# Filler matmuls on TensorE through the ramp-up and drain steps of the attention pipeline in phase 1

A Trainium2 kernel in raw Bass, reviewed for correctness before it was run.

## The reference

~~~python
import numpy as np
import jax
import jax.numpy as jnp
def _softmax(x, axis=-1):
    return jax.nn.softmax(x, axis=axis)
def _gelu(x):
    return jax.nn.gelu(x, approximate=True)
def _silu(x):
    return jax.nn.silu(x)
def _sigmoid(x):
    return jax.nn.sigmoid(x)
def _layernorm(x, axis=-1, eps=1e-05):
    m = jnp.mean(x, axis=axis, keepdims=True)
    v = jnp.var(x, axis=axis, keepdims=True)
    return (x - m) / jnp.sqrt(v + eps)
def _scatter_add(tgt, idx, src, axis=0):
    return tgt.at[idx].add(src)
def _segment_sum(src, seg, n):
    return jax.ops.segment_sum(src, seg, n)
kernel_name = 'mk_flamingo_gated_d1_seqx_r4_e060ec'
def setup_inputs(seed: int=0):
    np.random.seed(seed)
    _w = jnp.asarray
    def _rec_inputs():
        import jax
        import jax.numpy as jnp
        _rk = jax.random.key(seed)
        x = 7.22e-05 + 1 * jax.random.normal(jax.random.fold_in(_rk, 1), (32, 128, 512), jnp.float32)
        _lenS = 128 - jax.random.randint(jax.random.fold_in(_rk, 7), (32,), 0, max(1, 128 // 4) + 1, jnp.int32)
        _lenS2 = 128 - jax.random.randint(jax.random.fold_in(_rk, 8), (32,), 0, max(1, 128 // 4) + 1, jnp.int32)
        _ctx_512P = jax.random.normal(jax.random.fold_in(_rk, 11), (32, 16, 128), jnp.float32)
        _ctx_512c = jax.random.dirichlet(jax.random.fold_in(_rk, 511), 0.3 * jnp.ones((16,), jnp.float32), (32, 128))
        _ctx_512t = jnp.einsum('bsk,bkd->bsd', _ctx_512c, _ctx_512P)
        _ctx_512t = _ctx_512t * jax.lax.rsqrt(jnp.mean(jnp.square(_ctx_512t)) + 1e-12) * 0.953939
        ctx_512 = -0.000514642 + 1.00011 * (_ctx_512t + 0.3 * jax.random.normal(jax.random.fold_in(_rk, 611), (32, 128, 128), jnp.float32))
        _g = jax.random.normal(jax.random.fold_in(_rk, 9001), (2, 1), jnp.float32)
        _g = jnp.sign(_g) * jnp.maximum(jnp.abs(_g), 1.0) + (_g == 0) * 1.0
        g_xattn = _g[0]
        g_ffn = _g[1]
        return (x, ctx_512, g_xattn, g_ffn)
    x, ctx_512, g_xattn, g_ffn = _rec_inputs()
    def _L0_xattn_setup():
        import jax, jax.numpy as jnp
        import numpy as np
        import math
        NUM_Q_HEADS = 32
        NUM_KV_HEADS = 8
        key = jax.random.key(seed)
        k1, k2, k3 = jax.random.split(key, 3)
        B, S, E = (2, 512, 512)
        kv_E = NUM_KV_HEADS * (E // NUM_Q_HEADS)
        q = jax.random.normal(k1, (B, S, E), dtype=jnp.float32)
        k = jax.random.normal(k2, (B, S, kv_E), dtype=jnp.float32)
        v = jax.random.normal(k3, (B, S, kv_E), dtype=jnp.float32)
        return {'q': q, 'k': k, 'v': v}
    _L0_xattn_all = _L0_xattn_setup()
    _L0_xattn_in = {k: v for k, v in _L0_xattn_all.items() if k in ()}
    del _L0_xattn_all
    def _L0_ffn_setup():
        import jax, jax.numpy as jnp
        import numpy as np
        D = 512
        H_TOTAL = 2048
        E = 8
        K = 2
        HE = H_TOTAL // E
        B, S = (2, 512)
        key = jax.random.key(seed)
        ks = jax.random.split(key, 8)
        scale_up = 1.0 / np.sqrt(D)
        scale_dn = 1.0 / np.sqrt(HE)
        return {'x': jax.random.normal(ks[0], (B, S, D), dtype=jnp.float32), 'Wg1': jax.random.normal(ks[1], (E, D), dtype=jnp.float32) * 0.02, 'Wg2': jax.random.normal(ks[2], (E, E), dtype=jnp.float32) * 0.2, 'Wup': jax.random.uniform(ks[3], (E, HE, D), dtype=jnp.float32, minval=-scale_up, maxval=scale_up), 'bup': jax.random.uniform(ks[4], (E, HE), dtype=jnp.float32, minval=-scale_up, maxval=scale_up), 'Wdown': jax.random.uniform(ks[5], (E, D, HE), dtype=jnp.float32, minval=-scale_dn, maxval=scale_dn), 'bdown': jax.random.uniform(ks[6], (E, D), dtype=jnp.float32, minval=-scale_dn, maxval=scale_dn)}
    _L0_ffn_all = _L0_ffn_setup()
    _L0_ffn_in = {k: v for k, v in _L0_ffn_all.items() if k in ('Wg1', 'Wg2', 'Wup', 'bup', 'Wdown', 'bdown')}
    del _L0_ffn_all
    return {'x': x, 'ctx_512': ctx_512, 'g_xattn': g_xattn, 'g_ffn': g_ffn, 'L0_ffn_Wg1': _L0_ffn_in['Wg1'], 'L0_ffn_Wg2': _L0_ffn_in['Wg2'], 'L0_ffn_Wup': _L0_ffn_in['Wup'], 'L0_ffn_bup': _L0_ffn_in['bup'], 'L0_ffn_Wdown': _L0_ffn_in['Wdown'], 'L0_ffn_bdown': _L0_ffn_in['bdown']}
def reference(x, ctx_512, g_xattn, g_ffn, L0_ffn_Wg1, L0_ffn_Wg2, L0_ffn_Wup, L0_ffn_bup, L0_ffn_Wdown, L0_ffn_bdown):
    import jax
    import jax.numpy as jnp
    def _L0_xattn_ref(q, k, v):
        import jax, jax.numpy as jnp
        import numpy as np
        import math
        NUM_Q_HEADS = 32
        NUM_KV_HEADS = 8
        B, S, E = q.shape
        H, KV = (NUM_Q_HEADS, NUM_KV_HEADS)
        D = E // H
        G = H // KV
        scale = math.sqrt(D)
        qh = q.reshape(B, S, KV, G, D).transpose(0, 2, 3, 1, 4)
        kh = k.reshape(B, S, KV, D).transpose(0, 2, 1, 3)
        vh = v.reshape(B, S, KV, D).transpose(0, 2, 1, 3)
        scores = jnp.einsum('bkgsd,bktd->bkgst', qh, kh) / scale
        weights = jax.nn.softmax(scores, axis=-1)
        out = jnp.einsum('bkgst,bktd->bkgsd', weights, vh)
        return out.transpose(0, 3, 1, 2, 4).reshape(B, S, E)
    def _L0_ffn_ref(x, Wg1, Wg2, Wup, bup, Wdown, bdown):
        import jax, jax.numpy as jnp
        import numpy as np
        D = 512
        H_TOTAL = 2048
        E = 8
        K = 2
        HE = H_TOTAL // E
        B, S = (2, 512)
        Bd, Sd, Dd = x.shape
        T = Bd * Sd
        xt = x.reshape(T, Dd)
        logits = jnp.tanh(xt @ Wg1.T) @ Wg2.T
        _, top_idx = jax.lax.top_k(logits, K)
        top_logits = jnp.take_along_axis(logits, top_idx, axis=1)
        top_scores = jax.nn.softmax(top_logits.astype(jnp.float32), axis=1).astype(logits.dtype)
        rows = jnp.arange(T)[:, None]
        scores = jnp.zeros_like(logits).at[rows, top_idx].set(top_scores)
        up = jnp.einsum('td,ehd->teh', xt, Wup) + bup
        h = jax.nn.silu(up)
        down = jnp.einsum('teh,eoh->teo', h, Wdown) + bdown
        out = jnp.einsum('te,teo->to', scores, down)
        return out.reshape(Bd, Sd, Dd)
    x = x + jnp.tanh(g_xattn[0]) * _L0_xattn_ref(_layernorm(x, axis=-1), ctx_512, ctx_512)
    x = x + jnp.tanh(g_ffn[0]) * _L0_ffn_ref(_layernorm(x, axis=-1), L0_ffn_Wg1, L0_ffn_Wg2, L0_ffn_Wup, L0_ffn_bup, L0_ffn_Wdown, L0_ffn_bdown)
    return x
_drawn_inputs = setup_inputs
def setup_inputs(seed=0):
    import zlib
    import numpy as np
    out = dict(_drawn_inputs(seed))
    spreads = {}
    factors = {'L0_ffn_bup': 8.0, 'L0_ffn_bdown': 2.874}
    for name, (base, spread) in spreads.items():
        noise = np.random.default_rng([zlib.crc32(name.encode()), seed]).standard_normal(out[name].shape)
        drawn = base * np.exp(spread * noise) if base else spread * noise
        out[name] = jnp.asarray(drawn.astype(out[name].dtype))
    for name, factor in factors.items():
        out[name] = (out[name] * factor).astype(out[name].dtype)
    return out
~~~

## The kernel before

This version passed the check below.

Parts that the change does not touch are left out, as marked.

~~~python
import concourse.bass as bass
from concourse import mybir
from contextlib import ExitStack
F32 = mybir.dt.float32
F32R = mybir.dt.float32r
BF16 = mybir.dt.bfloat16
I32 = mybir.dt.int32
U32 = mybir.dt.uint32
ALU = mybir.AluOpType
ACT = mybir.ActivationFunctionType
X_AXIS = mybir.AxisListType.X
P = 128
B, S, D = 32, 128, 512
KV, G, HD = 8, 4, 16
H = KV * G
E, HE = 8, 256
DC, HC = D // P, HE // P
PAIRS = KV // 2
ROWS32 = 2 * HD
HALF = G * P
NA = 21
NB = B - NA
SPLIT = ((0, NA), (NA, NB))
REGION = tuple(P + n * S for _, n in SPLIT)
NTILES = tuple(2 * n + E - 1 for _, n in SPLIT)
TILE0 = (0, NTILES[0])
TILES = sum(NTILES)
ROWS = tuple(E * n for n in REGION)
WCHUNK = 512
WCOLS = E * (DC * HE + HC * D)
DOWN0 = E * DC * HE
EPS = 1e-5
TAB0 = 30
O_LOAD, O_NORM, O_S, O_ST, O_OUT, O_GATE, O_ROUTE, O_SLOT = range(8)
STEPS = B + O_SLOT
LOOP0 = 12
YRING = 3
RRING = 4
MIX0 = NTILES[0] + 9
RING = 4
def valid(b, n=B):
    return not isinstance(b, int) or 0 <= b < n
def wait(eng, sem, value):
    if not isinstance(value, int) or value > 0:
        eng.wait_ge(sem, value)
def pipeline(eng, step, steps, first, last, unroll):
    for s in range(first):
        step(s, s % unroll)
    with eng.Fori(0, (last - first) // unroll) as i:
        for u in range(unroll):
            step(i * unroll + (first + u), (first + u) % unroll)
    for s in range(last, steps):
        step(s, s % unroll)
def tile_pipeline(eng, step):
    for s in range(TILES + 4):
        step(s, s % 16, s == 0)
def split_at(b):
    return isinstance(b, int) and b >= NA
def part_of(t):
    return 1 if isinstance(t, int) and t >= NTILES[0] else 0
def mixed_at(s):
    return [m for m in range(NA) if isinstance(s, int) and MIX0 + m * (TILES + 2 - MIX0) // (NA - 1) == s]
def block_kernel(nc, x_d, ctx_d, gx_d, gf_d, wg1_d, wg2_d, w_d, bup_d, bdn_d, out_d):
    slots_d = [nc.dram_tensor(f"slots{i}", (ROWS[i], D), F32, kind="Internal").ap() for i in range(2)]
    y_d = [nc.dram_tensor(f"expert_out{i}", (NTILES[i] * P, D), F32, kind="Internal").ap() for i in range(2)]
    x2_d = nc.dram_tensor("x2_scratch", (B, S, D), F32, kind="Internal").ap()
    top = ExitStack()
    with top:
        def sb(name, shape, dt, stack=top):
            return stack.enter_context(nc.sbuf_tensor(name, shape, dt))
        def sem(name):
            return top.enter_context(nc.semaphore(name))
        slot_all = sb("slot_all", [P, 2 * B], F32)
        gap_all = sb("gap_all", [P, B], F32)
        run = [sb(f"run{i}", [P, E], F32) for i in range(2)]
        ebase = [sb(f"ebase{i}", [P, E], F32) for i in range(2)]
        tick = sb("tick", [P, 1], F32)
        tock = sb("tock", [P, 3], F32)
        ident_f = sb("ident_f", [P, P], F32)
        iota_t = sb("iota_t", [P, NTILES[0]], F32)
        e_diff = sb("e_diff", [P, E * E], F32)
        gates = sb("gates", [P, 2], F32)
        gates_raw = sb("gates_raw", [P, 2], F32)
        p12 = ExitStack()
        w_hi = sb("w_hi", [P, WCOLS], F32R, p12)
        w_lo = sb("w_lo", [P, WCOLS], F32R, p12)
        z_s = [sb(f"z_s{i}", [P, D], F32, p12) for i in range(RING)]
        count = sb("count", [P, E], F32, p12)
        ntile = sb("ntile", [P, E], F32, p12)
        tend = sb("tend", [P, E], F32, p12)
        row0 = sb("row0", [P, E], F32, p12)
        past = sb("past", [P, NTILES[0] * E], F32, p12)
        pastw = sb("pastw", [P, NTILES[0] * E], F32, p12)
        tile_e = sb("tile_e", [P, NTILES[0]], F32, p12)
        tile_r = sb("tile_r", [P, NTILES[0]], F32, p12)
        tab_e = sb("tab_e", [P, TILES], I32, p12)
        tab_r = sb("tab_r", [P, TILES], I32, p12)
        upto = sb("upto", [P, E * E], F32, p12)
        upton = sb("upton", [P, E * E], F32, p12)
        live = sb("live", [P, NTILES[0]], F32, p12)
        drop = sb("drop", [P, E + 1], F32, p12)
        shift = sb("shift", [P, 2 * NA], F32, p12)
        p1 = ExitStack()
        wst = sb("wst", [P, WCHUNK], F32, p1)
# ... lines 105 to 121 left out
        pick = [sb(f"pick{i}", [P, P], BF16, p1) for i in range(2)]
        ident_b = sb("ident_b", [P, P], BF16, p1)
        before = sb("before", [P, P], BF16, p1)
        ones_b = sb("ones_b", [P, P], BF16, p1)
# ... lines 126 to 175 left out
        s_ps = top.enter_context(nc.psum_tensor("s_ps", [P, 2 * HALF], F32))
        st_ps = top.enter_context(nc.psum_tensor("st_ps", [P, 2 * HALF], F32))
        bank_q, bank_a, bank_b, bank_c = (top.enter_context(nc.psum_tensor(f"bank_{n}", [P, 512], F32)) for n in "qabc")
        bank = [s_ps[:, 0:512], s_ps[:, 512:1024], st_ps[:, 0:512], st_ps[:, 512:1024],
                bank_q[:, :], bank_a[:, :], bank_b[:, :], bank_c[:, :]]
        const_ready = sem("const_ready")
        const_dma = sem("const_dma")
# ... lines 183 to 190 left out
        qt_done, kt_done, qt_copied, kt_copied = sem("qt_done"), sem("kt_done"), sem("qt_copied"), sem("kt_copied")
        s_done, max_done = sem("s_done"), sem("max_done")
        nm_hi, nm_lo, nmt_done, nmt_copied = sem("nm_hi"), sem("nm_lo"), sem("nmt_done"), sem("nmt_copied")
        st_done = [sem(f"st_done{i}") for i in range(2)]
        exp_done = [sem(f"exp_done{i}") for i in range(2)]
        pv_done, o_copied, on_done = sem("pv_done"), sem("o_copied"), sem("on_done")
        rden_done, att_done, res_done = (sem(n) for n in ("rden_done", "att_done", "res_done"))
        res_stored = [sem(f"res_stored{i}") for i in range(2)]
# ... lines 199 to 234 left out
        def _(sp):
            def step(s, u):
                b, p = s - O_LOAD, (u - O_LOAD) % 2
                if valid(b):
# ... lines 239 to 242 left out
                    sp.dma_start(c_in[p][:, :], ctx_d[bass.ds(b, 1), :, :].rearrange("a s d -> (a s) d")).then_inc(c_loaded[p], 16)
                b, p = s - O_OUT, (u - O_OUT) % 2
                if valid(b):
                    wait(sp, z_done, b - 1)
# ... lines 247 to 249 left out
                if valid(b):
                    wait(sp, w_lo_done, b)
                    sp.dma_start(wst[:, :], w_d[bass.ds(b, 1), :, :].rearrange("a p n -> (a p) n")).then_inc(w_loaded, 16)
                if isinstance(s, int) and s == 2:
                    sp.wait_ge(const_ready, 24)
                    for i in range(2):
# ... lines 256 to 286 left out
            def tile_step(s, u, fresh):
                t, p = s - 4, u % 2
                if valid(t, TILES):
                    part = part_of(t)
                    sp.wait_ge(y_done, t + 1)
                    sp.dma_start(y_d[part][bass.ds((t - TILE0[part]) * P, P), :], y_sb[p][:, :]).then_inc(y_stored[p], 16)
                if isinstance(s, int) and s >= 40 and s < 40 + RRING:
                    if s == 40:
                        sp.wait_ge(scatter_over, 1)
# ... lines 296 to 322 left out
        def _(pool):
# ... lines 324 to 327 left out
            g.memset(ident_f[:, :], 0.0).then_inc(const_ready, 1)
            g.memset(ident_b[:, :], 0.0).then_inc(const_ready, 1)
            g.memset(before[:, :], 0.0).then_inc(const_ready, 1)
            g.memset(ones_b[:, :], 1.0).then_inc(const_ready, 1)
# ... lines 332 to 339 left out
            for i in range(2):
                g.iota(ebase[i][:, :], [[REGION[i], E]], base=P, channel_multiplier=0,
                       allow_small_or_imprecise_dtypes=True).then_inc(const_ready, 1)
                g.iota(run[i][:, :], [[REGION[i], E]], base=P, channel_multiplier=0,
                       allow_small_or_imprecise_dtypes=True).then_inc(const_ready, 1)
            g.iota(iota_t[:, :], [[1, NTILES[0]]], base=0, channel_multiplier=0,
                   allow_small_or_imprecise_dtypes=True).then_inc(const_ready, 1)
            g.iota(e_diff[:, :], [[-1, E], [1, E]], base=0, channel_multiplier=0,
                   allow_small_or_imprecise_dtypes=True).then_inc(const_ready, 1)
            pool.wait_ge(const_ready, 20)
            for m in (ident_f, ident_b):
                g.affine_select(out=m[:, :], in_=m[:, :], compare_op=ALU.not_equal, fill=1.0, base=0,
                                pattern=[[-1, P]], channel_multiplier=1).then_inc(const_ready, 1)
# ... lines 353 to 363 left out
            def step(s, u):
                b0 = s - O_LOAD
                b1 = s - O_NORM
                b5, p5_, q5 = s - O_GATE, (u - O_GATE) % 2, (u - O_GATE) % RING
                b7, q7 = s - O_SLOT, (u - O_SLOT) % RING
                if valid(b1):
                    pool.wait_ge(w_hi_done, b1 + 1)
                    g.tensor_tensor(w_lo[:, bass.ds(b1 * WCHUNK, WCHUNK)], wst[:, :],
                                    w_hi[:, bass.ds(b1 * WCHUNK, WCHUNK)].bitcast(F32),
                                    ALU.subtract).then_inc(w_lo_done, 1)
                if valid(b5):
# ... lines 375 to 430 left out
        def _(act):
# ... lines 432 to 440 left out
            def step(s, u):
                b1, p1_, r1 = s - O_NORM, (u - O_NORM) % 2, (u - O_NORM) % RING
                b3, p3_ = s - O_ST, (u - O_ST) % 2
                b4 = s - O_OUT
                b5 = s - O_GATE
                b6 = s - O_ROUTE
# ... lines 447 to 453 left out
                def o_out(b, grp):
                    act.wait_ge(pv_done, 2 * b + grp + 1)
                    wait(act, on_done, 2 * b + grp)
                    a.activation(o_sb[:, :], bank_a[:, :], ACT.Copy).then_inc(o_copied, 1)
                if valid(b4):
                    exps(b4, 1, 0)
# ... lines 460 to 467 left out
                if valid(b4):
                    exps(b4, 1, 1)
                    o_out(b4, 0)
                if valid(b1):
                    act.wait_ge(c_loaded[p1_], ring2(b1, p1_))
                    wait(act, pv_done, 2 * (b1 - 3))
                    a.activation(v_aug[r1][:, :].rearrange("p (k c) -> p k c", c=32)[:, :, 0:HD],
                                 c_in[p1_][:, :].rearrange("p (k d) -> p k d", d=HD), ACT.Copy,
                                 scale=gates[:, 0:1]).then_inc(v_done, 1)
                if valid(b3):
                    exps(b3, 0, 0)
                if valid(b1):
                    act.wait_ge(kt_done, b1 + 1)
                    wait(act, st_done[1], 2 * (b1 - 4) + 2)
                    for i in range(2):
                        a.activation(k_t[r1][:, i * P:(i + 1) * P], bank_c[:, 0:P], ACT.Copy,
                                     scale=parity[:, i:i + 1]).then_inc(kt_copied, 1)
                    act.wait_ge(qt_done, b1 + 1)
                    a.activation(q_t[r1][:, :], bank_q[:, :], ACT.Copy).then_inc(qt_copied, 1)
                if valid(b4):
# ... lines 488 to 490 left out
                if valid(b5):
                    if isinstance(b5, int) and b5 == 0:
                        act.wait_ge(pads_done, 32)
                    act.wait_ge(zt_done, b5 + 1)
# ... lines 495 to 507 left out
            def tile_step(s, u, fresh):
# ... lines 509 to 514 left out
                if valid(t, TILES):
# ... lines 516 to 518 left out
                    if t + RING < TILES:
                        n, part = t + RING, part_of(t + RING)
                        if n == NTILES[0]:
                            act.wait_ge(tab_done[1], 1)
                            act.wait_ge(scatter_over, 1)
                        row = act.value_load(tab_r[0:1, n:n + 1], min_val=0, max_val=ROWS[part] - P)
                        act.dma_start(z_s[n % RING][:, :], slots_d[part][bass.ds(row, P), :]
                                      ).then_inc(tile_loaded[n % RING], 16)
                t, p = s - 2, (u - 2) % 2
# ... lines 528 to 539 left out
        def _(dve):
# ... lines 541 to 567 left out
            def then(ins):
                step_of(ins)
                dve.wait_ge(tab_step, link[0])
            def tables(part, n):
                first, nb = SPLIT[part]
                nt, t0 = NTILES[part], TILE0[part]
                cols = slice(2 * first, 2 * (first + nb))
                ov = past[:, 0:E * nb].rearrange("p (e i) -> p e i", e=E)
# ... lines 576 to 579 left out
                if n == 0:
                    dve.wait_ge(run_done, first + nb)
                    step_of(v.tensor_tensor(count[:, :], run[part][:, :], ebase[part][:, :], ALU.subtract))
                    then(v.tensor_scalar(upto[:, :], e_diff[:, :], 0.0, None, ALU.is_le))
                if n == 1:
# ... lines 585 to 593 left out
                if n == 4:
                    then(v.tensor_reduce(tend[:, :], un, X_AXIS, ALU.add))
                    then(v.scalar_tensor_tensor(row0[:, :], tend[:, :], float(-P), run[part][:, :], ALU.mult, ALU.add))
                if n == 5:
                    step_of(v.tensor_copy(drop[:, 0:1], row0[:, 0:1]))
# ... lines 599 to 612 left out
                if n == 11:
                    v.scalar_tensor_tensor(tab_r[:, t0:t0 + nt], tile_r[:, 0:nt], row0[:, 0:1], live[:, 0:nt], ALU.add,
                                           ALU.mult).then_inc(tab_done[part], 1)
                    v.tensor_scalar(tab_e[:, t0:t0 + nt], tile_e[:, 0:nt], float(E - 1), None,
                                    ALU.min).then_inc(tab_done[part], 1)
                if n == 12:
                    dve.wait_ge(slotall_done, first + nb)
                    then(v.tensor_tensor(bv, slot_all[:, cols].unsqueeze(2).to_broadcast([P, 2 * nb, E]),
                                         ebase[part][:, :].unsqueeze(1).to_broadcast([P, 2 * nb, E]), ALU.is_ge))
                if n == 13:
                    then(v.tensor_tensor(bv, bv, drop[:, 0:E].unsqueeze(1).to_broadcast([P, 2 * nb, E]), ALU.mult))
# ... lines 624 to 639 left out
            def step(s, u):
                b0, p0_ = s - O_LOAD, (u - O_LOAD) % 2
                b1, p1_ = s - O_NORM, (u - O_NORM) % 2
                b2, p2_ = s - O_S, (u - O_S) % 2
                b3, p3_ = s - O_ST, (u - O_ST) % 2
                b4, q4 = s - O_OUT, (u - O_OUT) % RING
                b5, p5_, q5 = s - O_GATE, (u - O_GATE) % 2, (u - O_GATE) % RING
                b6, p6_ = s - O_ROUTE, (u - O_ROUTE) % 2
                b7, p7_, q7 = s - O_SLOT, (u - O_SLOT) % 2, (u - O_SLOT) % RING
                def maxima(j):
                    half, i = j // 2, j % 2
                    dve.wait_ge(s_done, 4 * b2 + j + 1)
                    out = (nmax[p2_][:, :].rearrange("s (g k) -> s g k", g=G)[:, 2 * i:2 * i + 2, 4 * half:4 * half + 4]
                           .rearrange("s g (r c) -> s r g c", r=2))
                    v.tensor_reduce(out, s_ps[:, :].rearrange("s (r g c t) -> s r g c t", r=2, g=2, c=2),
                                    X_AXIS, ALU.max, negate=True).then_inc(max_done, 1)
                if valid(b3):
                    hi, lo = (nm_parts[:, :].rearrange("s (n c) -> s n c", c=HD)[:, :, j:j + 1] for j in range(2))
                    src = nmax[p3_][:, :].unsqueeze(2)
                    dve.wait_ge(max_done, 4 * b3 + 4)
                    wait(dve, nmt_done, b3)
                    v.tensor_copy(hi, src).then_inc(nm_hi, 1)
                    dve.wait_ge(nm_hi, b3 + 1)
                    v.tensor_tensor(lo, src, hi, ALU.subtract).then_inc(nm_lo, 1)
                if valid(b2):
                    maxima(0)
                if valid(b5):
# ... lines 667 to 670 left out
                if valid(b5):
                    attend(b5, q5, 1)
                if valid(b2):
                    maxima(1)
                if valid(b1):
                    dve.wait_ge(n_rs, b1 + 1)
                    wait(dve, qt_done, b1)
                    v.tensor_scalar(q_perm[:, :].rearrange("s (g k d) -> s k g d", g=G, d=HD),
                                    x_in[p1_][:, :].rearrange("s (k g d) -> s k g d", g=G, d=HD),
# ... lines 680 to 693 left out
                if valid(b6):
                    dve.wait_ge(lg2_done, b6 + 1)
                    v.tensor_copy(lg_sb[p6_][:, :], bank_c[:, 0:E]).then_inc(lg_copied, 1)
                if valid(b2):
                    maxima(2)
                if valid(b7):
# ... lines 700 to 722 left out
                if valid(b6):
# ... lines 724 to 726 left out
                    v.max_index(idx8[:, :], top8[:, :], lg_sb[p6_][:, :]).then_inc(idx_done, 1)
                if valid(b2):
                    maxima(3)
                if valid(b0):
# ... lines 731 to 739 left out
                if valid(b6):
# ... lines 741 to 743 left out
                    v.tensor_scalar(m2[p6_][:, :], e_diff[:, 0:E], idxf[:, 1:2], None,
                                    ALU.is_equal).then_inc(masks_done, 1)
                if isinstance(s, int) and s >= TAB0:
                    for n in range(3 * (s - TAB0), min(3 * (s - TAB0) + 3, 15)):
                        tables(0, n)
# ... lines 749 to 757 left out
                    dve.wait_ge(tab_done[1], 2)
                if valid(s - 2, TILES):
                    expert[s - 2] = expert_of(dve, s - 2)
                t, p = s - 3, (u - 3) % 2
                if valid(t, TILES):
                    dve.wait_ge(hh_done, t + 1)
                    wait(dve, dn_done, t - 1)
                    v.tensor_tensor(hl[p][:, :], bank[4 + p][:, 0:HE], hh[p][:, :].bitcast(F32),
                                    ALU.subtract).then_inc(hl_done, 1)
                t, p = s - 1, (u - 1) % 2
                if valid(t, TILES):
                    dve.wait_ge(zh_done, t + 1)
                    wait(dve, up_done, t - 1)
                    v.tensor_tensor(zl[p][:, :], bank[p][:, :], zh[p][:, :].bitcast(F32),
                                    ALU.subtract).then_inc(zl_done, 1)
                t, p = s - 2, (u - 2) % 2
                if valid(t, TILES):
                    if t == 0:
                        dve.wait_ge(bup_loaded, 16)
                    dve.wait_ge(up_done, t + 1)
                    wait(dve, tanh_done, t - 1)
                    v.tensor_tensor(u_sb[p][:, :], bank[2 + p][:, 0:HE], bup[:, bass.ds(expert[t] * HE, HE)],
                                    ALU.add).then_inc(u_done, 1)
                t, p = s - 4, u % 2
                if valid(t, TILES):
                    if t == 0:
                        dve.wait_ge(bdn_loaded, 16)
                    dve.wait_ge(dn_done, t + 1)
                    wait(dve, y_stored[p], ring2(t - 2, p))
                    v.scalar_tensor_tensor(y_sb[p][:, :], bank[6 + p][:, :], 0.5, bdn[:, bass.ds(expert[t] * D, D)],
                                           ALU.mult, ALU.add).then_inc(y_done, 1)
                t, p = s - 2, (u - 2) % 2
                if valid(t, TILES):
                    dve.wait_ge(tanh_done, t + 1)
                    wait(dve, ht_done, t - 1)
                    v.scalar_tensor_tensor(t_sb[p][:, :], t_sb[p][:, :], 1.0, u_sb[p][:, :], ALU.add,
                                           ALU.mult).then_inc(h_done, 1)
                if s == 6:
                    tables(0, 15)
                if 8 <= s < 12:
                    weights_of_choices(s - 8)
                if 14 <= s < 30:
                    tables(1, s - 14)
                for m in mixed_at(s - 1):
                    dve.wait_ge(scaled, m + 1)
                    dve.wait_ge(y1_loaded[m % YRING], 16 * (m // YRING + 1))
                    v.scalar_tensor_tensor(y1[m % YRING][:, :], y1[m % YRING][:, :], coef[0][:, m:m + 1],
                                           y2[m % YRING][:, :], ALU.mult, ALU.add).then_inc(mix1, 1)
            tile_pipeline(dve, tile_step)
            for i in range(NB):
                m = NA + i
                dve.wait_ge(r_late_in[i], 16)
                dve.wait_ge(y1_late_in[i], 16)
                v.scalar_tensor_tensor(r_late[i][:, :], y1_late[i][:, :], coef[0][:, m:m + 1], r_late[i][:, :],
                                       ALU.mult, ALU.add).then_inc(late1, 1)
                dve.wait_ge(late1, i + 1)
                dve.wait_ge(y2_late_in[i], 16)
                v.scalar_tensor_tensor(r_late[i][:, :], y2_late[i][:, :], coef[1][:, m:m + 1], r_late[i][:, :],
                                       ALU.mult, ALU.add).then_inc(late2, 1)
        @block.tensor
        def _(pe):
            t_ = nc.tensor
            pe.wait_ge(const_ready, 24)
            pe.wait_ge(const_dma, 64)
            pe.wait_ge(pick_done, 2)
            def step(s, u):
                b1, p1_ = s - O_NORM, (u - O_NORM) % 2
                b2, r2 = s - O_S, (u - O_S) % RING
                b3, p3_, r3 = s - O_ST, (u - O_ST) % 2, (u - O_ST) % RING
                b4, p4_, r4 = s - O_OUT, (u - O_OUT) % 2, (u - O_OUT) % RING
                b5, q5 = s - O_GATE, (u - O_GATE) % RING
                b6 = s - O_ROUTE
                b7, p7_ = s - O_SLOT, (u - O_SLOT) % 2
                ends = isinstance(s, int)
                def weighted_sum(b, r, grp):
                    pe.wait_ge(exp_done[grp], 2 * b + 2)
                    pe.wait_ge(v_done, b + 1)
                    wait(pe, o_copied, 2 * b + grp)
                    for j in range(4):
                        k = 4 * grp + j
                        last = t_.matmul(bank_a[32 * j:32 * j + 32, :], v_aug[r][:, 32 * k:32 * k + 32],
                                         probs[:, k * G * S:(k + 1) * G * S], start=True, stop=True,
                                         tile_position=(0, 32 * j))
                    last.then_inc(pv_done, 1)
                def rows_back(b, grp):
                    pe.wait_ge(o_copied, 2 * b + grp + 1)
                    for g_ in range(G):
                        last = t_.transpose(bank_b[:, P * g_:P * g_ + P], o_sb[:, S * g_:S * g_ + S], ident_f[:, :])
                    last.then_inc(on_done, 1)
                def scores(j):
                    half, i = j // 2, j % 2
                    b, r, p = (b4, r4, p4_) if half == 0 else (b3, r3, p3_)
                    over = 1 - half
                    def part(gg):
                        for rr in range(2):
                            row, g_ = ROWS32 * (2 * half + rr), 2 * i + gg
                            last = t_.matmul(s_ps[:, HALF * rr + 2 * P * gg:HALF * rr + 2 * P * (gg + 1)],
                                             q_t[r2][row:row + ROWS32, P * g_:P * (g_ + 1)],
                                             k_t[r2][row:row + ROWS32, :], start=True, stop=True,
                                             tile_position=(row, 0))
                        return last
                    if valid(b2):
                        if j == 0:
                            pe.wait_ge(qt_copied, b2 + 1)
                            pe.wait_ge(kt_copied, 2 * b2 + 2)
                        wait(pe, max_done, 4 * b2 + j)
                        part(0)
                    if valid(b):
                        if i == 1:
                            pe.wait_ge(exp_done[over], 2 * b + 1)
                        elif over == 1:
                            pe.wait_ge(exp_done[0], 2 * b + 2)
                        elif valid(b - 1):
                            pe.wait_ge(exp_done[1], 2 * b)
                        if over == 0 and i == 0:
                            pe.wait_ge(nmt_copied, b + 1)
                        for rr in range(2):
                            row = ROWS32 * (2 * over + rr)
                            t_.matmul(st_ps[:, HALF * rr:HALF * (rr + 1)],
                                      k_t[r][row:row + ROWS32, P * i:P * (i + 1)],
                                      q_t[r][row:row + ROWS32, :], start=True, stop=False, tile_position=(row, 0))
                    if valid(b2):
                        part(1).then_inc(s_done, 1)
                    if valid(b):
                        for rr in range(2):
                            row = ROWS32 * (2 * over + rr)
                            last = t_.matmul(st_ps[:, HALF * rr:HALF * (rr + 1)], pick[i][row:row + ROWS32, :],
                                             nm_t[p][row:row + ROWS32, :], start=False, stop=True,
                                             tile_position=(row, 0))
                        last.then_inc(st_done[over], 1)
                scores(0)
                if valid(b6):
                    pe.wait_ge(zt_copied, b6 + 1)
                    for c in range(DC):
                        last = t_.matmul(bank_c[0:E, 0:S], wg1[:, c * E:(c + 1) * E], z_t[:, P * c:P * c + P],
                                         start=(c == 0), stop=(c == DC - 1))
                    last.then_inc(lg1_done, 1)
                if valid(b3):
                    pe.wait_ge(nm_lo, b3 + 1)
                    pe.wait_ge(qt_copied, b2 + 1 if valid(b2) else B)
                    for g_ in range(G):
                        last = t_.transpose(bank_q[:, :].bitcast(BF16)[:, P * g_:P * g_ + P],
                                            nm_parts[:, P * g_:P * g_ + P], ident_b[:, :])
                    last.then_inc(nmt_done, 1)
                scores(1)
                if valid(b7):
                    pe.wait_ge(m12_done, b7 + 1)
                    pe.wait_ge(att_done, 2 * b5 + 2 if valid(b5) else 2 * B)
                    t_.matmul(bank_b[:, 0:E], before[:, :], m12[p7_][:, :], start=True, stop=True)
                    t_.matmul(bank_b[:, E:2 * E], ones_b[:, :], m12[p7_][:, :], start=True,
                              stop=True).then_inc(rank_done, 1)
                if valid(b6):
                    pe.wait_ge(th_done, b6 + 1)
                    t_.matmul(bank_c[:, 0:E], th_sb[:, :], wg2[:, :], start=True, stop=True).then_inc(lg2_done, 1)
                if valid(b4):
                    weighted_sum(b4, r4, 0)
                scores(2)
                if valid(b4):
                    if valid(b7):
                        pe.wait_ge(run_done, b7 + 1)
                    elif valid(b5):
                        pe.wait_ge(att_done, 2 * b5 + 2)
                    rows_back(b4, 0)
                    weighted_sum(b4, r4, 1)
                if valid(b1):
                    pe.wait_ge(c_loaded[p1_], ring2(b1, p1_))
                    if valid(b6):
                        pe.wait_ge(lg_copied, b6 + 1)
                    elif valid(b5 - 1 if ends else 0):
                        pe.wait_ge(zt_copied, b5)
                    t_.transpose(bank_c[:, 0:P], c_in[p1_][:, :], ident_f[:, :]).then_inc(kt_done, 1)
                    pe.wait_ge(n_done, b1 + 1)
                    if valid(b3):
                        pe.wait_ge(nmt_copied, b3 + 1)
                    elif valid(b2):
                        pe.wait_ge(qt_copied, b2 + 1)
                    for g_ in range(G):
                        last = t_.transpose(bank_q[:, P * g_:P * g_ + P], q_perm[:, P * g_:P * g_ + P], ident_f[:, :])
                    last.then_inc(qt_done, 1)
                scores(3)
                if valid(b5):
                    pe.wait_ge(z_done, b5 + 1)
                    if valid(b1):
                        pe.wait_ge(kt_copied, 2 * b1 + 2)
                    elif valid(b6):
                        pe.wait_ge(lg_copied, b6 + 1)
                    for c in range(DC):
                        last = t_.transpose(bank_c[:, P * c:P * c + P], z[q5][:, P * c:P * c + P], ident_f[:, :])
                    last.then_inc(zt_done, 1)
                if valid(b4):
                    pe.wait_ge(att_done, 2 * b4 + 1)
                    rows_back(b4, 1)
            pipeline(pe, step, STEPS, LOOP0, NA + O_SLOT, RING)
            pe.drain().then_inc(phase1_over, 1)
            pe.wait_ge(phase1_over, 4)
            pe.wait_ge(tab_done[0], 2)
            expert = [None, None]
            def tile_step(s, u, fresh):
                expert[1] = expert[0]
                if isinstance(s, int) and s - 2 == NTILES[0]:
                    pe.wait_ge(tab_done[1], 2)
                if valid(s - 2, TILES):
                    expert[0] = expert_of(pe, s - 2)
                t, p, r = s - 1, (u - 1) % 2, (u - 1) % RING
                if valid(t, TILES):
                    pe.wait_ge(tile_loaded[r], ring4(t, r, 16))
                    for c in range(DC):
                        last = t_.transpose(bank[p][:, P * c:P * c + P], z_s[r][:, P * c:P * c + P], ident_f[:, :])
                    last.then_inc(ft_done, 1)
                t, p = s - 3, (u - 3) % 2
                if valid(t, TILES):
                    pe.wait_ge(h_done, t + 1)
                    for c in range(HC):
                        last = t_.transpose(bank[4 + p][:, P * c:P * c + P], t_sb[p][:, P * c:P * c + P], ident_f[:, :])
                    last.then_inc(ht_done, 1)
                t, p = s - 2, (u - 2) % 2
                if valid(t, TILES):
                    pe.wait_ge(zl_done, t + 1)
                    o = bank[2 + p][:, 0:HE]
                    for c in range(DC):
                        cols = bass.ds(expert[0] * (DC * HE) + c * HE, HE)
                        t_.matmul(o, zh[p][:, P * c:P * c + P], w_hi[:, cols], start=(c == 0), stop=False)
                        t_.matmul(o, zh[p][:, P * c:P * c + P], w_lo[:, cols], start=False, stop=False)
                        last = t_.matmul(o, zl[p][:, P * c:P * c + P], w_hi[:, cols], start=False, stop=(c == DC - 1))
                    last.then_inc(up_done, 1)
                t, p = s - 3, (u - 3) % 2
                if valid(t, TILES):
                    if fresh:
                        expert[1] = expert_of(pe, t)
                    wait(pe, y_done, t - 1)
                    pe.wait_ge(hl_done, t + 1)
                    for c in range(HC):
                        cols = bass.ds(expert[1] * (HC * D) + (DOWN0 + c * D), D)
                        o = bank[6 + p][:, :]
                        t_.matmul(o, hh[p][:, P * c:P * c + P], w_hi[:, cols], start=(c == 0), stop=False)
                        t_.matmul(o, hh[p][:, P * c:P * c + P], w_lo[:, cols], start=False, stop=False)
                        last = t_.matmul(o, hl[p][:, P * c:P * c + P], w_hi[:, cols], start=False, stop=(c == HC - 1))
                    last.then_inc(dn_done, 1)
            tile_pipeline(pe, tile_step)
_INS = ["x", "ctx_512", "g_xattn", "g_ffn", "wg1", "wg2", "w", "bup", "bdn"]
def kernel(x, ctx_512, g_xattn, g_ffn, L0_ffn_Wg1, L0_ffn_Wg2, L0_ffn_Wup, L0_ffn_bup, L0_ffn_Wdown, L0_ffn_bdown):
    import numpy as np
    import concourse.bacc as bacc
    from concourse.bass_utils import run_bass_kernel_spmd
    wup, wdown = np.asarray(L0_ffn_Wup), np.asarray(L0_ffn_Wdown)
    up = wup.reshape(E, HE, DC, P).transpose(3, 0, 2, 1).reshape(P, DOWN0)
    down = wdown.reshape(E, D, HC, P).transpose(3, 0, 2, 1).reshape(P, WCOLS - DOWN0)
    w = np.concatenate([up, down], axis=1).reshape(P, WCOLS // WCHUNK, WCHUNK).transpose(1, 0, 2)
    data = {
        "x": x, "ctx_512": ctx_512, "g_xattn": g_xattn, "g_ffn": g_ffn,
        "wg1": np.asarray(L0_ffn_Wg1).reshape(E, DC, P).transpose(2, 1, 0).reshape(P, DC * E),
        "wg2": np.asarray(L0_ffn_Wg2).T,
        "w": w,
        "bup": np.asarray(L0_ffn_bup).reshape(1, E * HE),
        "bdn": np.asarray(L0_ffn_bdown).reshape(1, E * D),
    }
    nc = bacc.Bacc("TRN2", target_bir_lowering=False, num_devices=1)
    arrays, args = {}, []
    for name in _INS:
        a = np.ascontiguousarray(data[name])
        arrays[f"in_{name}"] = a
        args.append(nc.dram_tensor(f"in_{name}", a.shape, mybir.dt.from_np(a.dtype), kind="ExternalInput").ap())
    out = nc.dram_tensor("out", (B, S, D), F32, kind="ExternalOutput").ap()
# ... lines 1021 to 1024 left out
~~~

## The change

The change keeps TensorE active where the software pipeline is only partly full, so that the array's clock gate does not fall back to half rate. A helper, `keep_busy`, multiplies the bf16 identity by itself into `bank_a`, and runs in the ramp steps before attention output starts and in the drain steps after the last output is copied. In the drain the score matmuls are also re-issued into `s_ps` once all row maxima are taken. None of the filler results is read, and the filler signals no semaphore.

~~~diff
--- before.py
+++ after.py
@@ -35,8 +35,9 @@
 STEPS = B + O_SLOT
 LOOP0 = 12
 YRING = 3
 RRING = 4
+RAMP_FILL, DRAIN_FILL = 14, 12
 MIX0 = NTILES[0] + 9
 RING = 4
 def valid(b, n=B):
     return not isinstance(b, int) or 0 <= b < n
@@ -819,8 +820,11 @@
             t_ = nc.tensor
             pe.wait_ge(const_ready, 24)
             pe.wait_ge(const_dma, 64)
             pe.wait_ge(pick_done, 2)
+            def keep_busy(n):
+                for _i in range(n):
+                    t_.matmul(bank_a[:, 0:P], ident_b[:, :], ident_b[:, :], start=True, stop=True)
             def step(s, u):
                 b1, p1_ = s - O_NORM, (u - O_NORM) % 2
                 b2, r2 = s - O_S, (u - O_S) % RING
                 b3, p3_, r3 = s - O_ST, (u - O_ST) % 2, (u - O_ST) % RING
@@ -844,8 +848,12 @@
                     for g_ in range(G):
                         last = t_.transpose(bank_b[:, P * g_:P * g_ + P], o_sb[:, S * g_:S * g_ + S], ident_f[:, :])
                     last.then_inc(on_done, 1)
                 def scores(j):
+                    if ends and s >= B + O_OUT:
+                        if j == 0 and s == B + O_OUT:
+                            pe.wait_ge(o_copied, 2 * B)
+                        keep_busy(DRAIN_FILL)
                     half, i = j // 2, j % 2
                     b, r, p = (b4, r4, p4_) if half == 0 else (b3, r3, p3_)
                     over = 1 - half
                     def part(gg):
@@ -861,8 +869,12 @@
                             pe.wait_ge(qt_copied, b2 + 1)
                             pe.wait_ge(kt_copied, 2 * b2 + 2)
                         wait(pe, max_done, 4 * b2 + j)
                         part(0)
+                    elif ends and s >= B + O_S:
+                        if j == 0:
+                            pe.wait_ge(max_done, 4 * B)
+                        part(0)
                     if valid(b):
                         if i == 1:
                             pe.wait_ge(exp_done[over], 2 * b + 1)
                         elif over == 1:
@@ -877,15 +889,19 @@
                                       k_t[r][row:row + ROWS32, P * i:P * (i + 1)],
                                       q_t[r][row:row + ROWS32, :], start=True, stop=False, tile_position=(row, 0))
                     if valid(b2):
                         part(1).then_inc(s_done, 1)
+                    elif ends and s >= B + O_S:
+                        part(1)
                     if valid(b):
                         for rr in range(2):
                             row = ROWS32 * (2 * over + rr)
                             last = t_.matmul(st_ps[:, HALF * rr:HALF * (rr + 1)], pick[i][row:row + ROWS32, :],
                                              nm_t[p][row:row + ROWS32, :], start=False, stop=True,
                                              tile_position=(row, 0))
                         last.then_inc(st_done[over], 1)
+                    if ends and s < O_OUT and valid(b2):
+                        keep_busy(RAMP_FILL)
                 scores(0)
                 if valid(b6):
                     pe.wait_ge(zt_copied, b6 + 1)
                     for c in range(DC):
@@ -925,8 +941,10 @@
                         pe.wait_ge(lg_copied, b6 + 1)
                     elif valid(b5 - 1 if ends else 0):
                         pe.wait_ge(zt_copied, b5)
                     t_.transpose(bank_c[:, 0:P], c_in[p1_][:, :], ident_f[:, :]).then_inc(kt_done, 1)
+                    if ends and b1 == 0:
+                        keep_busy(RAMP_FILL)
                     pe.wait_ge(n_done, b1 + 1)
                     if valid(b3):
                         pe.wait_ge(nmt_copied, b3 + 1)
                     elif valid(b2):
@@ -947,8 +965,9 @@
                 if valid(b4):
                     pe.wait_ge(att_done, 2 * b4 + 1)
                     rows_back(b4, 1)
             pipeline(pe, step, STEPS, LOOP0, NA + O_SLOT, RING)
+            keep_busy(DRAIN_FILL)
             pe.drain().then_inc(phase1_over, 1)
             pe.wait_ge(phase1_over, 4)
             pe.wait_ge(tab_done[0], 2)
             expert = [None, None]
~~~

## The check

The check is the build for the chip, then a run in the instruction-level simulator with its race detector on. The run must end, and the outputs must be finite and agree with the reference within bounds. The ways it can end:

A. it passes
B. a data race: two accesses to the same memory (SBUF, PSUM or DRAM) that nothing orders, a PSUM bank conflict among them
C. a semaphore race: a wait that different increments can meet, or an increment or clear that is not ordered with a wait and can change what the wait sees
D. deadlock or hang: instructions wait on each other for ever, whether the build finds the cycle, the simulator stops, or the run times out
E. NaN or inf turns up in an output or on the way
F. wrong values: finite, but they differ from the reference by more than the check allows
G. a read of memory that was never written or still holds another tile's data, or an access out of bounds
H. the build refuses the kernel: no space, an operand or instruction that the hardware rules do not allow, or a check of the builder such as low-precision accumulation
I. the chip stops the program with an error

## The review, before the run

**Which steps change.** `pipeline(pe, step, STEPS, LOOP0, NA + O_SLOT, RING)` runs steps 0..11 and 28..38 statically and 12..27 in the loop. Every new branch begins with `ends`, which is false for the loop variable. In the loop `valid(b2)` is true, so the `elif` is never reached. The loop body is unchanged.

**`bank_a`, ramp.**
- Filler runs at s=1 (`b1 == 0`) and at the end of each `scores(j)` for s=2 and 3.
- The first real writer is `weighted_sum(b4, r4, 0)` at s=4. It comes later in PE program order, uses `start=True`, and rewrites all four quadrants and 512 columns.
- ACT reads the bank only after `act.wait_ge(pv_done, 2 * b + grp + 1)`, so it cannot be reading during the ramp. The filler's `start=True` clears only bits in this bank, where no group is open.

**`bank_a`, drain.**
- Filler starts at s=36, where b4=32, so no `weighted_sum` remains.
- The last reader is `o_out(31, 1)`, which takes `o_copied` to 64. The guard `pe.wait_ge(o_copied, 2 * B)` asks for exactly 64. PE had already waited for 64 in `rows_back(31, 1)` at s=35, so the guard adds no deadlock.
- Later calls, the one after the pipeline included, need no further wait.

**`s_ps`, drain.**
- Filler parts run from s=34, where b2=32. The only visible phase 1 reader is `maxima`, which increments `max_done` four times per batch, 4·32=128 in total.
- `pe.wait_ge(max_done, 4 * B)` at s=34, j=0 precedes the first filler write. Later j need no wait because nothing reads `s_ps` again before phase 2.
- `part(1)` in the filler branch has no `then_inc(s_done, 1)`, so the count stays at 128.

**Cycle check on the new `max_done` wait.** It needs DVE to finish `maxima(3)` of s=33, which needs `s_done` 128 from PE's `scores(3)` at s=33. This is the same relation as the steady-state `wait(pe, max_done, 4 * b2 + j)` with j=0, one step further. The visible DVE waits before that point at s=33 concern PE work of step 33 or earlier.

**Filler operands.** At s=34..38, r2 is 0, 1, 2, 3, 0. By the visible code, all four `q_t` and `k_t` slots hold batches 28..31. The last ACT write is at s=32, and PE waited for `qt_copied` 32 and `kt_copied` 64 at s=33. In the visible code there is no uninitialised read and no writer in flight. `ident_b` is covered by `pe.wait_ge(const_ready, 24)` and already serves the `nm_parts` transposes.

**Row tiles in one bank.** Filler parts move from rows 0/32 (j=0,1) to rows 64/96 (j=2,3) in the same two banks without an evacuation between. The Trainium skill's PSUM page warns about different row tiles writing one bank at the same time. At s=34 and 35 `weighted_sum` lies between. From s=36 each `scores(j)` opens with twelve full-array matmuls. Within one j, both parts use the same row tile per bank. The writes are in order and separated.

**Open accumulation groups.** `st_ps` groups stay open across `part(1)`, as before. That write goes to banks 0 and 1, while `st_ps` is in banks 2 and 3. `keep_busy` runs outside any open group.

**Hand-over to phase 2.** `ident_b` lives in `p1`, and the filler keeps reading phase 1 SBUF until the end. `keep_busy(DRAIN_FILL)` stands before `pe.drain().then_inc(phase1_over, 1)`, so the count also covers the filler. Phase 2 transposes overwrite `bank[0]`, `bank[1]` and `bank[5]` from PE itself, and other engines read them only after `ft_done` or `ht_done`.

**Least trusted place.** Some other engine's left-out code might overwrite `q_t`, `k_t` or `ident_b` before `phase1_over` reaches 4. Their last reads move from s=34 or 35 to the end of the phase. The prefetch target `z_s` is kept in `p12`, outside `p1`, which suggests that early starters avoid `p1`. `before` and `ones_b`, also in `p1`, were already read at s=38.

**Build and numerics.** The filler is a 128×128 bf16 matmul to 128 fp32 columns, well inside one bank. Nothing reads its result, so outputs do not change.

Chances: A 91%, B 4%, C 0.5%, D 2%, E 0.5%, F 0.5%, G 0.5%, H 0.5%, I 0.5%.

Forecast: A

## The result

The version failed with a data race.

~~~text
PsumBankConflict: PSUM bank conflict (core 0): PE WRITE(s_ps) and the earlier PE WRITE(s_ps) both use PSUM bank 0, partitions 0-31, and nothing orders them: the earlier instruction is PE instruction #2221 and engine PE is only synchronized with PE instructions through #2216. PSUM collision: two Tensor Engine matmuls from different row tiles (stationary operands at SBUF partitions 0 and 64, tiling mode 32x128) write the same PSUM bank quadrant (partitions 0-127 and 0-127) without ordering. The PE array runs different row tiles of one tiling mode concurrently; on trn2 this is NRT error 1004 (PSUM_COLLISION) at 4 or more fp32 columns per matmul and silently wrong sums at 1-2 columns. Order the two with a semaphore wait, or put them on different banks. (neuron-cc's scheduler fences such pairs, in a pass concourse does not run; Tile serializes the accesses to each PSUM bank.)
Prior Instruction I-10723 :  PE Matmult out=[dt.float32@s_ps_set+256:[[1024, 128], [1, 256]]] in=[dt.float32@k_t0_set:[[256, 32], [1, 256]], dt.float32@q_t0_set+384:[[512, 32], [1, 128]]] start_tensor_calc=True stop_tensor_calc=True tile_size=(32, 128) tile_position=(0, 0) 
Current Instruction I-10740 :  PE Matmult out=[dt.float32@s_ps_set:[[1024, 128], [1, 256]]] in=[dt.float32@k_t0_set+16384:[[256, 32], [1, 256]], dt.float32@q_t0_set+32768:[[512, 32], [1, 128]]] start_tensor_calc=True stop_tensor_calc=True tile_size=(32, 128) tile_position=(64, 0) 
~~~

## The repair

A later version passed the same check. Against the failing version:

~~~diff
--- before.py
+++ after.py
@@ -864,40 +864,34 @@
                                              k_t[r2][row:row + ROWS32, :], start=True, stop=True,
                                              tile_position=(row, 0))
                         return last
                     if valid(b2):
                         if j == 0:
                             pe.wait_ge(qt_copied, b2 + 1)
                             pe.wait_ge(kt_copied, 2 * b2 + 2)
                         wait(pe, max_done, 4 * b2 + j)
                         part(0)
-                    elif ends and s >= B + O_S:
-                        if j == 0:
-                            pe.wait_ge(max_done, 4 * B)
-                        part(0)
                     if valid(b):
                         if i == 1:
                             pe.wait_ge(exp_done[over], 2 * b + 1)
                         elif over == 1:
                             pe.wait_ge(exp_done[0], 2 * b + 2)
                         elif valid(b - 1):
                             pe.wait_ge(exp_done[1], 2 * b)
                         if over == 0 and i == 0:
                             pe.wait_ge(nmt_copied, b + 1)
                         for rr in range(2):
                             row = ROWS32 * (2 * over + rr)
                             t_.matmul(st_ps[:, HALF * rr:HALF * (rr + 1)],
                                       k_t[r][row:row + ROWS32, P * i:P * (i + 1)],
                                       q_t[r][row:row + ROWS32, :], start=True, stop=False, tile_position=(row, 0))
                     if valid(b2):
                         part(1).then_inc(s_done, 1)
-                    elif ends and s >= B + O_S:
-                        part(1)
                     if valid(b):
                         for rr in range(2):
                             row = ROWS32 * (2 * over + rr)
                             last = t_.matmul(st_ps[:, HALF * rr:HALF * (rr + 1)], pick[i][row:row + ROWS32, :],
                                              nm_t[p][row:row + ROWS32, :], start=False, stop=True,
                                              tile_position=(row, 0))
                         last.then_inc(st_done[over], 1)
                     if ends and s < O_OUT and valid(b2):
                         keep_busy(RAMP_FILL)
~~~

## Which parts matter

Each of these was run through the same check:

- only the part of the repair at lines 873 to 876 (from `elif ends and s >= B + O_S:`) of the failing version: failed with a data race ("PsumBankConflict: PSUM bank conflict (core 0): PE WRITE(s_ps) and the earlier DVE READ(s_ps) both use PSUM bank 0, partitions 0-31, and nothing orders them: the earlier instruction is DVE instruction #944 and engine PE is only synchronized with DVE instructions through #941. Two engines may not access one 2048-byte PSUM bank within the same 32-partition quadrant at the same time, reads included and whether or not their bytes overlap (here partitions 0-127 on DVE and 0-127 on PE): the bank is one single-ported RAM per partition and the hardware does not a")
- only the part of the repair at lines 893 to 894 (from `elif ends and s >= B + O_S:`) of the failing version: failed with a data race, as before

## Why

**The lines.** The fault is in the filler branches of `scores`: `elif ends and s >= B + O_S:` followed by `part(0)`, and the same condition followed by `part(1)`. They rewrite `s_ps` without the per-`j` wait that the real branch has.

**What the message names.**
- The prior instruction writes `s_ps_set+256`, which is rr=0 and gg=1. It reads `k_t0` at row 0 and `q_t0` at column 384, so g_=3, i=1 and half=0. That is `part(1)` of j=1.
- The current instruction writes `s_ps_set` at offset 0 from row 64 (16384/256) and q column 0. That is `part(0)` of j=2.
- Both write bank 0, from row tiles 0 and 64.

**The step.** `k_t0` means r2=0, so among the filler steps 34 to 38 only s=34 and s=38 qualify. At s=34 the emitted instructions, waits included, run as follows:

- After I-10723 come one more score matmul, two `pick` matmuls, two waits and two matmuls for b7, and one wait and one matmul for b6.
- Then come three waits and four matmuls of `weighted_sum`.
- The next is `part(0)` of j=2, 17 instructions later, which is I-10740.
- The same count at s=38 gives 18.

So this is s=34, the first filler step, at its first change of row tile.

**Why nothing orders them.** In a real batch `part(1).then_inc(s_done, 1)` releases DVE's `maxima(j)`. PE then waits on `wait(pe, max_done, 4 * b2 + j)` before the next j. That wait protects DVE's read, and it also gives PE a completion signal for its own earlier score matmuls.

The filler keeps one wait, `pe.wait_ge(max_done, 4 * B)` at j=0, and its `part(1)` increments nothing. A later wait can therefore cover the filler only through another PE increment issued after it, and by the message no wait before j=2 did so for j=1's filler writes.

Counting matmuls and transposes back from #2221 gives two `st_ps` writes (#2220, #2219), then two `part(0)` writes (#2218, #2217). #2216 is then the last `nm_parts` transpose, which carries `nmt_done`. That matches "only synchronized with PE instructions through #2216". Which wait passes that knowledge to PE depends on left-out code.

**The repair.** It deletes both filler branches, and both deletions are needed.
- With only lines 893 to 894 removed, `part(0)` remains. On the numbering above, j=1's `part(0)` writes (#2217, #2218) are also later than #2216, and j=2 again uses row 64. That run failed with a data race, as before; its message is not printed.
- With only lines 873 to 876 removed, the `max_done` guard goes too, and `part(1)` then races an earlier DVE read of `s_ps`.

Together the deletions cure the fault, because the unordered writes no longer exist. They give up the score filler in the drain. `keep_busy`, its calls, `RAMP_FILL`, `DRAIN_FILL` and the `o_copied` wait are unchanged in the version that passed, so by themselves they do not fail this check.

**Not settled.** Keeping the filler while holding it to one row tile per bank, or signalling and waiting between row-tile changes, might also pass; not run.

## On a chip

The Trainium skill's PSUM page says that concurrent TensorE writes from different row tiles into one bank and quadrant raise error 1004 at four or more columns, and these matmuls write 256. Whether this pair would really overlap on silicon is not shown: by the code, full-height matmuls such as those of `weighted_sum` lie between the two. The filler sums are never read, so the harm would be the error status rather than wrong outputs.

## The review in hindsight

The review found the right hazard and then dismissed it. Under "Row tiles in one bank" it noted the move from rows 0/32 to rows 64/96 in the same banks and cited the rule. It then closed with "The writes are in order and separated." That took program order and intervening matmuls as ordering. The rule it cited leaves the synchronisation to software, and no semaphore was looked for.

The earlier slip is "Later j need no wait because nothing reads `s_ps` again before phase 2." It assumed that the wait existed only to protect DVE's read. The visible code showed otherwise: `wait(pe, max_done, 4 * b2 + j)` stands before every j, including j=2, where the row tile changes. Its chain through `s_done` also told PE that the previous score matmuls had completed. Asking which PE wait between j=1's filler and j=2's `part(0)` depends on that filler would have turned up no increment from it, since the filler's `part(1)` has no `then_inc`.

The review noted that missing increment, but only to confirm that the count stays at 128. It named left-out overwriters of `q_t` and `k_t` as the place of least trust, and gave B 4%.

## What to carry to other kernels

When work is re-issued as filler without its semaphores, list everything the removed waits ordered, including the engine's own earlier writes and not only the consumer's read. Two TensorE matmuls from different row tiles of one tiling mode into one PSUM bank and quadrant need a completion wait or an explicit drain between them, or different banks. Program order, and unrelated matmuls in between, did not satisfy this check. A guard placed inside one filler branch may also protect the other, as the partial repair showed.
